# A change to a kernel

A Trainium2 kernel in Tile. Each change is traced through the code before it is run; then its result is given, and at the end why.

## The inputs

From the reference program:

~~~python
kernel_name = 'mk_cond_resid_d2_seqx_r4_e79b26'
~~~

The reference program's inputs, by name, type and shape:

~~~text
x: float32 [2, 1024, 256]
cond_1024: float32 [2, 256]
L0_cond_W_in: float32 [256, 256]
L0_cond_b_in: float32 [256]
L0_cond_Wih0: float32 [768, 256]
L0_cond_Whh0: float32 [768, 256]
L0_cond_bih0: float32 [768]
L0_cond_bhh0: float32 [768]
L0_cond_Wih1: float32 [768, 256]
L0_cond_Whh1: float32 [768, 256]
L0_cond_bih1: float32 [768]
L0_cond_bhh1: float32 [768]
L0_cond_W_out: float32 [256, 256]
L0_cond_b_out: float32 [256]
L0_cond_W_gate: float32 [256, 256]
L0_cond_b_gate: float32 [256]
L1_cond_router_W: float32 [512, 8]
L1_cond_router_bias: float32 [8]
L1_cond_w1: float32 [256, 512]
L1_cond_w3: float32 [256, 512]
L1_cond_w2: float32 [512, 256]
L1_cond_W1e: float32 [8, 256, 256]
L1_cond_W2e: float32 [8, 256, 256]
~~~

## The kernel

This version passes the check below. Parts that the changes do not touch are left out, as marked.

~~~python
from contextlib import ExitStack
import concourse.bass as bass
import concourse.tile as tile
from concourse import mybir
from concourse.masks import make_identity
from concourse._compat import with_exitstack
FP = mybir.dt.float32
BF = mybir.dt.bfloat16
I32 = mybir.dt.int32
F16 = mybir.dt.float16
AF = mybir.ActivationFunctionType
ALU = mybir.AluOpType
AX = mybir.AxisListType
PSUM = bass.MemoryType.PSUM
P = 128
B = 2
T = 1024
D = 256
KD = D // P
N = B * T
HS = 512
KS = HS // P
E = 8
Q = 4
U = D // Q
WIDE = 6 * U + 8
R = P // Q
J = R // B
S = T // J
AHEAD = (64, 44)
LAG = 2
TOL = 2.0**-18
TB = 512
GS = 8
MB = 256
NT = N // P
BIG = 3.0e38
NB = 2 * NT + E - 1
IDS = 8
NW = -(-NB // IDS)
ROWS = 32
EARLY = 2
B_IN, B_OUT, B_GATE, COND, RBIAS = 0, 2, 4, 6, 10
PACKED = 18
@with_exitstack
def gru_moe(ctx, tc, xT, vec, bias, w_in, wih0, whh0, wih1, whh1, w_out, w_gate, router, w1, w3, w2, w1e, w2e, out):
    nc = tc.nc
    const = ctx.enter_context(tc.tile_pool(name="const", bufs=1))
    def weights(src, k, m, name, pool=const):
        t = pool.tile([P, k, m], FP, name=name)
        nc.sync.dma_start(out=t, in_=src.rearrange("(k p) m -> p k m", p=P))
        return t
    def by_sum(ps):
        return ps[:, 0 : 6 * U].rearrange("p (u c) -> p c u", c=6)
    def cols(i):
        return slice(R * i, R * (i + 1))
    vec_sb = const.tile([P, PACKED], FP, name="vec_sb")
    nc.scalar.dma_start(out=vec_sb, in_=vec)
    w_in_sb = weights(w_in, KD, D, "w_in_sb")
    x_sb = const.tile([P, KD, N], FP, name="x_sb")
    xT_v = xT.rearrange("(k p) n -> p k n", p=P)
    def load_x(n0, n):
        nc.sync.dma_start(out=x_sb[:, :, n0 : n0 + n], in_=xT_v[:, :, n0 : n0 + n])
    load_x(0, MB)
    hs1 = const.tile([P, KD, N], FP, name="h1")
    count = const.tile([P, 1], I32, name="count")
    inputs = const.tile([P, S, 4, U], FP, name="inputs")
    room = inputs.rearrange("p s c u -> p s (c u)")
    ident = const.tile([P, P], FP, name="ident")
    make_identity(nc, ident)
    ones = const.tile([P, 1], FP, name="ones")
    nc.vector.memset(ones, 1.0)
    warm = const.tile([P, 1], FP, name="warm")
    nc.scalar.activation(warm, ones, AF.Sigmoid)
    mix_bias = const.tile([P, KD, B], FP, name="mix_bias")
    for k in range(KD):
        nc.vector.tensor_scalar(
            mix_bias[:, k, :],
            vec_sb[:, COND + k * B : COND + (k + 1) * B],
            vec_sb[:, B_IN + k : B_IN + k + 1],
            None,
            ALU.add,
        )
    class Steps:
        def __init__(self, stack, tag, on_pe, rest_of_x):
            def pool(name, **kw):
                return stack.enter_context(tc.tile_pool(name=name + tag, **kw))
            self.gru_only = gru_only = pool("gru_only", bufs=1)
            self.edge = edge = pool("edge", bufs=1)
            self.step_pool = pool("step", bufs=3)
            self.p_step, self.p_work = pool("p_step", bufs=1, space=PSUM), pool("p_work", bufs=4, space=PSUM)
            self.sums, self.rows, self.states, self.starts, self.start_rows = ({} for _ in range(5))
            self.both = [edge.tile([P, 2, 3, U], FP, name=f"both{layer}") for layer in range(2)]
            def load_bias(layer):
                nc.sync.dma_start(out=self.both[layer].rearrange("p i g u -> p (i g u)"), in_=bias[layer])
            load_bias(0)
            wih0_sb = weights(wih0, KD, 3 * D, "wih0_sb", gru_only)
            whh0_sb = weights(whh0, KD, 3 * D, "whh0_sb", gru_only)
            rest_of_x()
            load_bias(1)
            wih1_sb = weights(wih1, KD, 3 * D, "wih1_sb", gru_only)
            whh1_sb = weights(whh1, KD, 3 * D, "whh1_sb", gru_only)
            self.wih, self.whh = (wih0_sb, wih1_sb), (whh0_sb, whh1_sb)
            self.parts, self.sum_bias = {}, {}
            if on_pe:
                self.parted()
            self.mixed_pool = pool("mixed", bufs=2)
        def bank(self, name):
            return self.p_work.tile([P, TB], FP, name=name, tag="work")
        def sum_of_biases(self, layer, less_z=False):
            both = self.both[layer]
            bt = self.sum_bias[layer] = self.gru_only.tile([P, 4, U], FP, name=f"bt{layer}")
            nc.vector.tensor_copy(bt[:, 0, :], both[:, 1, 2, :])
            nc.vector.tensor_tensor(bt[:, 1:3, :], both[:, 0, 0:2, :], both[:, 1, 0:2, :], ALU.add)
            nc.vector.tensor_copy(bt[:, 3, :], both[:, 0, 2, :])
            if less_z:
                nc.vector.tensor_scalar(bt[:, 2, :], bt[:, 2, :], -1.0, None, ALU.mult)
            return bt
        def negate(self, engine, weights_sb, i):
            part = weights_sb.rearrange("p k (q g u) -> p (k q) g u", q=Q, g=3)[:, :, i, :]
            engine.tensor_scalar(part, part, -1.0, None, ALU.mult)
        def parted(self):
            self.picks = self.gru_only.tile([P, Q, R], BF, name="picks")
            nc.gpsimd.memset(self.picks, 0.0)
            for q in range(Q):
                nc.gpsimd.memset(self.picks[32 * q : 32 * q + 3, q, :], 1.0)
            upto = self.gru_only.tile([P, 3], FP, name="upto")
            nc.vector.memset(upto, 0.0)
# ... lines 129 to 131 left out
            only = self.gru_only.tile([P, 3], FP, name="only")
            nc.vector.tensor_copy(only, upto)
            nc.vector.tensor_tensor(only[:, 1:3], upto[:, 1:3], upto[:, 0:2], ALU.subtract)
            for layer in range(2):
                bt = self.sum_of_biases(layer)
                part = self.gru_only.tile([P, 4, U], BF, name=f"part{layer}")
                for i in range(3):
                    rounded = self.edge.tile([P, 4, U], BF, name=f"rounded{layer}{i}")
                    nc.vector.tensor_copy(rounded, bt)
                    if i < 2:
                        rest = self.edge.tile([P, 4, U], FP, name=f"rest{layer}{i}")
                        nc.vector.tensor_tensor(rest, bt, rounded, ALU.subtract)
                        bt = rest
                    if i == 0:
                        nc.vector.tensor_scalar(part, rounded, only[:, 0:1], None, ALU.mult)
                    else:
                        nc.vector.scalar_tensor_tensor(part, rounded, only[:, i : i + 1], part, ALU.mult, ALU.add)
                self.parts[layer] = part
        def mix(self, n0):
            mixed = self.mixed_pool.tile([P, KD, MB], FP, name="mixed")
            def piece(m):
                ps = self.bank("ps_mix")[:, 0:MB]
                def products():
                    for k in range(KD):
                        last = nc.tensor.matmul(
                            out=ps,
                            lhsT=w_in_sb[:, k, m * P : (m + 1) * P],
                            rhs=x_sb[:, k, n0 : n0 + MB],
                            start=(k == 0),
                            stop=(k == KD - 1),
                        )
                    return last
                def rest(b):
                    of = ps.rearrange("p (s b j) -> p s b j", b=B, j=J)
                    to = mixed[:, m, :].rearrange("p (s b j) -> p s b j", b=B, j=J)
                    nc.scalar.activation(to[:, :, b, :], of[:, :, b, :], AF.Tanh, bias=mix_bias[:, m, b : b + 1])
                return products, lambda: rest(0), lambda: rest(1)
            return mixed, [piece(m) for m in range(KD)]
        def times_input(self, layer, out, given, start, given_by_act=False, halves=range(KD)):
            for k in halves:
                for q in range(Q):
                    last = nc.tensor.matmul(
                        out=out[cols(q), :, :],
                        lhsT=given(k),
                        rhs=self.wih[layer][:, k, q * 3 * U : (q + 1) * 3 * U].rearrange("p (g u) -> p g u", g=3),
                        start=start and k == 0,
# ... lines 178 to 180 left out
                    )
            return last
        def begin(self, layer, given):
            ps = self.sums[layer] = self.p_step.tile([P, WIDE], FP, name=f"ps_step{layer}", bufs=2)
            for q in range(Q):
                nc.tensor.matmul(
                    out=by_sum(ps)[cols(q), 0:4, :],
                    lhsT=self.picks[:, q, :],
                    rhs=self.parts[layer],
                    start=True,
                    stop=False,
                    tile_position=(0, 32 * q),
                )
            self.times_input(layer, by_sum(ps)[:, 1:4, :], given, False)
        def add_state(self, layer, given_by_act=False):
            for k in range(KD):
                for q in range(Q):
                    nc.tensor.matmul(
                        out=by_sum(self.sums[layer])[cols(q), 0:3, :],
                        lhsT=self.states[layer][:, k, :],
                        rhs=self.whh[layer][:, k, q * 3 * U : (q + 1) * 3 * U].rearrange("p (g u) -> p g u", g=3),
                        start=False,
                        stop=(k == KD - 1),
                        tile_position=(0, 32 * q),
                        skip_group_check=given_by_act,
                    )
        def finish(self, layer, to):
            ps, h = self.sums[layer], self.rows[layer]
            def new(name, width=U):
                return self.step_pool.tile([P, width], FP, name=f"{name}{layer}")
# ... lines 211 to 213 left out
            nc.scalar.activation(r, sums[:, 1, :], AF.Sigmoid)
            nc.scalar.activation(z, sums[:, 2, :], AF.Sigmoid)
            nc.vector.tensor_tensor(a, sums[:, 0, :], r, ALU.mult)
            nc.vector.tensor_tensor(s, a, sums[:, 3, :], ALU.add)
            nc.scalar.activation(n, s, AF.Tanh)
            nc.vector.tensor_tensor(zh, z, h, ALU.mult)
            nc.vector.scalar_tensor_tensor(zn, z, 1.0, n, ALU.subtract, ALU.mult)
            nc.vector.tensor_tensor(row, zh, zn, ALU.subtract)
            nc.vector.transpose(to, row)
            self.rows[layer], self.states[layer] = row, to
        def finish_scanned(self, layer, to, tick, before_n, after_n, between):
            ps, h = self.sums[layer], self.rows[layer]
            sums = by_sum(ps)
            gates = self.gates[layer][tick % 2]
            nc.scalar.activation(gates[:, :, :, 1], sums[:, 1:3, :], AF.Sigmoid)
            s = ps[:, 4 : 4 + 6 * U : 3]
            nc.vector.tensor_tensor_scan(
                s,
                gates[:, 0, :, :].rearrange("p u i -> p (u i)"),
                ps[:, 0 : 6 * U : 3],
                0.0,
                ALU.mult,
                ALU.add,
            )
            n = self.step_pool.tile([P, U, 2], FP, name=f"n{layer}")
            before_n()
            nc.scalar.activation(n[:, :, 0], s[:, 1 : 2 * U : 2], AF.Tanh, scale=-1.0)
            after_n()
            nc.vector.scalar_tensor_tensor(n[:, :, 1], gates[:, 1, :, 1], 1.0, h, ALU.subtract, ALU.mult)
            between()
            row = self.step_pool.tile([P, U, 2], FP, name=f"row{layer}")
            nc.vector.tensor_tensor_scan(
                row.rearrange("p u i -> p (u i)"),
                gates[:, 1, :, :].rearrange("p u i -> p (u i)"),
                n.rearrange("p u i -> p (u i)"),
                0.0,
                ALU.mult,
                ALU.subtract,
            )
            nc.vector.transpose(to, row[:, :, 1])
            self.rows[layer], self.states[layer] = row[:, :, 1], to
    later = {}
    def load_later():
        for name, src, k, m in (
            ("w_gate", w_gate, KD, D),
            ("w_out", w_out, KD, D),
            ("router", router, 2 * KD, E),
            ("w1", w1, KD, HS),
            ("w3", w3, KD, HS),
            ("w2", w2, KS, D),
            ("w1e", w1e, E * KD, D),
            ("w2e", w2e, E * KD, D),
        ):
            later[name] = weights(src, k, m, name + "_sb")
    dram = ctx.enter_context(tc.tile_pool(name="dram", bufs=1, space=bass.MemoryType.DRAM))
    front = Front(tc, const, dram, room, hs1, x_sb, vec_sb, ident, later)
    with ExitStack() as stack:
        g = Steps(stack, "", on_pe=False, rest_of_x=lambda: load_x(MB, TB - MB))
        g.gates = [
            [g.gru_only.tile([P, 2, U, 2], FP, name=f"gates{layer}{i}") for i in range(2)] for layer in range(2)
        ]
        for pair in g.gates:
            for t in pair:
                nc.gpsimd.memset(t, 0.0)
        for n0 in range(TB, N, TB):
            load_x(n0, TB)
        load_later()
        edge = g.edge
        h0_pool = stack.enter_context(tc.tile_pool(name="h0", bufs=4))
        zero_state = g.gru_only.tile([P, KD, R], FP, name="zero_state")
        nc.vector.memset(zero_state, 0.0)
        zero_row = g.gru_only.tile([P, U], FP, name="zero_row")
        nc.vector.memset(zero_row, 0.0)
        of_state = g.sum_of_biases(0, less_z=True)[:, 0, :].unsqueeze(1).to_broadcast([P, MB // R, U])
        def spread(i):
            nc.vector.tensor_copy(inputs[:, i * (MB // R) : (i + 1) * (MB // R), 0, :], of_state)
        spread(0)
        def input_piece(i):
            ps = g.bank("ps_in")[:, 0 : 3 * U].rearrange("p (c u) -> p c u", c=3)
            def products():
                at = i * R % MB
                mixed = mixes[i * R // MB]
                return g.times_input(0, ps, lambda k: mixed[:, k, at : at + R], True)
            def rest():
                nc.vector.tensor_tensor(inputs[:, i, 1:4, :], ps, g.sum_bias[0][:, 1:4, :], ALU.add)
            return products, rest, lambda: None
        banks = [[g.p_step.tile([P, WIDE], FP, name=f"ps_step{layer}{i}") for i in range(2)] for layer in range(2)]
        zeros = g.gru_only.tile([P, 6 * U], BF, name="zeros")
        nc.vector.memset(zeros, 0.0)
        for bank in (banks[0] + banks[1]) * 3:
            for q in range(Q):
                nc.tensor.matmul(
                    out=bank[cols(q), 0 : 6 * U],
                    lhsT=zeros[:, 0:R],
                    rhs=zeros,
                    start=True,
                    stop=True,
                    tile_position=(0, 32 * q),
                )
        def given(layer, name, end):
            t = edge.tile([P, KD, R], FP, name=f"{name}{layer}")
            nc.gpsimd.memset(t, 0.0)
            for b in range(B):
                nc.vector.tensor_copy(t[:, :, b * J + 1 : (b + 1) * J], end[:, :, b * J : (b + 1) * J - 1])
            return t
        def turned(state, name):
            t = edge.tile([P, U], FP, name=name)
            nc.vector.transpose(t, state.rearrange("p k r -> p (k r)"))
            return t
        def fit(layer):
            off = edge.tile([P, KD, R], FP, name=f"off{layer}")
            nc.vector.tensor_tensor(off, given(layer, "end", g.states[layer]), g.starts[layer], ALU.subtract)
            off = turned(off, f"off_row{layer}")
            most = edge.tile([P, 2], FP, name=f"most{layer}")
            nc.vector.tensor_reduce(most[:, 0:1], off, AX.X, ALU.max, apply_absolute_value=True)
            nc.vector.tensor_reduce(most[:, 1:2], g.start_rows[layer], AX.X, ALU.max, apply_absolute_value=True)
            t = edge.tile([P, 1], FP, name=f"fit{layer}")
            nc.vector.scalar_tensor_tensor(t, most[:, 1:2], TOL, most[:, 0:1], ALU.mult, ALU.is_ge)
            return t
        def position(layer, tick):
            return tick - AHEAD[0] - LAG * layer
        def runs(layer, tick):
            return -AHEAD[layer] <= position(layer, tick) < S
        def prepare(layer, tick):
            if runs(layer, tick):
                return nc.scalar.copy(
                    by_sum(banks[layer][tick % 2])[:, 0:4, :],
                    g.sum_bias[1] if layer else inputs[:, position(0, tick) % S, :, :],
                )
        def feed(tick, halves):
            if halves and runs(1, tick):
                fed = h0[tick - LAG]
                return g.times_input(
                    1, by_sum(banks[1][tick % 2])[:, 1:4, :], lambda k: fed[:, k, :], False, True, halves
                )
        def let_wait(ins, copied):
            if ins is not None and copied is not None:
                sync = mybir.DependencyInfo(mybir.DependencyClass.Sync, mybir.DependencyReason.DATA)
                tc.add_manual_dep(ins.ins, copied.ins.name, sync, reason="the next product adds to it")
        fits, h0 = [], {}
        mixes = {}
        def mix_pieces():
            for i, n0 in enumerate(range(0, N, MB)):
                mixes[i], pieces = g.mix(n0)
                yield from pieces
        def input_pieces():
            for i in range(S):
                yield input_piece(i)
        mixing, making = mix_pieces(), input_pieces()
        def take(pieces, n):
            return [p for _, p in zip(range(n), pieces)]
        def work_of(tick):
            return take(in_turn, 1 if runs(1, tick) else 2)
        def do(pieces, part):
            for piece in pieces:
                last = piece[part]()
            return last if pieces else None
        def pieces_in_turn():
            for _ in range(MB // R, S, MB // R):
                for which in (mixing, making, mixing, *[making] * (MB // R - 1)):
                    yield from take(which, 1)
            yield from making
        for piece in take(mixing, 2):
            for part in piece:
                part()
        g.negate(nc.vector, g.wih[0], 1)
        for piece in take(making, 1):
            for part in piece:
                part()
        g.negate(nc.vector, g.whh[0], 2)
        prepare(0, 0)
        for piece in take(making, 1):
            for part in piece:
                part()
        in_turn = pieces_in_turn()
        places = {}
        def place(tick, where, what):
            places.setdefault((tick, where), []).append(what)
        def placed(tick, where):
            last = None
            for what in places.pop((tick, where), ()):
                last = what()
            return last
        def plan(group):
            first = AHEAD[0] + LAG + (group + 1) * GS
            for i, (m, b) in enumerate((m, b) for m in range(KD) for b in range(B)):
                place(first + i, "product", lambda m=m, b=b: front.products(g.bank, group, m, b))
            for i in range(2 * KD):
                m, half = divmod(i, 2)
                place(first + 2 * m + 2, f"scan{half}", lambda m=m, half=half: front.add_x(group, m, half))
            for i in range(2):
                tile = group * GS * R // P + i
                place(first + 5 + i, "product", lambda tile=tile: front.turn(g.bank, tile))
                place(first + 6 + i, "n0", lambda tile=tile: front.keep(tile))
                place(first + 6 + i, "scan0", lambda tile=tile: front.keep_logits(tile))
            place(first + 7, "end", lambda: front.give(group))
        for group in range(S // GS - 1):
            plan(group)
        g.negate(nc.gpsimd, g.wih[1], 1)
        g.negate(nc.gpsimd, g.whh[1], 2)
        with tc.manual_schedule():
            for tick in range(AHEAD[0] + S + LAG):
                now = [layer for layer in range(2) if runs(layer, tick)]
                for layer in now:
                    if layer not in g.states:
                        g.states[layer], g.rows[layer] = zero_state, zero_row
                    elif position(layer, tick) == 0:
                        g.starts[layer] = g.states[layer] = given(layer, "start", g.states[layer])
                        g.start_rows[layer] = g.rows[layer] = turned(g.starts[layer], f"start_row{layer}")
                work = work_of(tick)
                busy = work or (tick, "product") in places
                copied = []
                for layer in now:
                    g.sums[layer] = banks[layer][tick % 2]
                    g.add_state(layer, True)
                    if layer == 0:
                        last = do(work, 0) or placed(tick, "product")
                        if not busy:
                            feed(tick + 1, [0])
                        to = h0[tick] = h0_pool.tile([P, KD, R], FP, name="h0")
                        g.finish_scanned(
                            0,
                            to,
                            tick,
                            lambda: placed(tick, "n0"),
                            lambda: copied.append(prepare(0, tick + 1)),
                            lambda: (do(work if 1 in now else [], 1), placed(tick, "scan0")),
                        )
                    else:
                        last = feed(tick + 1, range(KD) if busy or 0 not in now else [1])
                        if 0 not in now:
                            placed(tick, "product")
                        to = hs1[:, :, cols(position(1, tick) % S)]
                        g.finish_scanned(
                            1,
                            to,
                            tick,
                            lambda: 0 in now or placed(tick, "n0"),
                            lambda: prepare(1, tick + LAG),
                            lambda: (0 in now or placed(tick, "scan0"), placed(tick, "scan1")),
                        )
                if 1 not in now:
                    do(work, 1)
                    if 0 < tick + 1 < N // MB:
                        spread(tick + 1)
                    elif tick + 1 == N // MB:
                        g.sum_of_biases(1, less_z=True)
                    elif tick == 12:
                        front.prepare(g.bank)
                    prepare(1, tick + LAG)
                    last = feed(tick + 1, range(KD)) or last
                do(work, 2)
                placed(tick, "end")
                if copied:
                    let_wait(last, copied[0])
                for layer in now:
                    if position(layer, tick) == S - 1:
                        fits.append(fit(layer))
            front.all_of(g.bank, S // GS - 1)
            assert not places
        nc.vector.tensor_tensor(fits[0], fits[0], fits[1], ALU.mult)
        ps = g.bank("ps_fit")[:, 0:1]
        nc.tensor.matmul(out=ps[0:1, :], lhsT=fits[0], rhs=ones, start=True, stop=True)
        nc.vector.tensor_copy(count[0:1, :], ps[0:1, :])
    moe(tc, "", front, out)
    n_fit = nc.values_load(count[0:1, 0:1], min_val=0, max_val=P)
    with tc.If(n_fit < P):
        with ExitStack() as stack:
            g = Steps(stack, "_turn", on_pe=True, rest_of_x=lambda: load_x(0, N))
            all_mixed = room[:, 0 : KD * N // D, :].rearrange("p (k s) d -> p k (s d)", k=KD)
            for n0 in range(0, N, MB):
                mixed, pieces = g.mix(n0)
                for piece in pieces:
                    for part in piece:
                        part()
                nc.vector.tensor_copy(all_mixed[:, :, n0 : n0 + MB], mixed)
            turn_rows = [g.edge.tile([P, U], FP, name=f"turn_row{layer}") for layer in range(2)]
            turn_states = [g.edge.tile([P, KD, R], FP, name=f"turn_state{layer}") for layer in range(2)]
            column = g.edge.tile([P, KD, R], FP, name="column")
            for t in (*turn_rows, *turn_states, column):
                nc.vector.memset(t, 0.0)
            with tc.For_i(0, T, 1) as t:
# ... lines 496 to 501 left out
                for layer in range(2):
                    g.rows[layer], g.states[layer] = turn_rows[layer], turn_states[layer]
                    g.begin(layer, lambda k: (column, turn_states[0])[layer][:, k, :])
                    g.add_state(layer)
                    g.finish(layer, turn_states[layer])
                    nc.vector.tensor_copy(turn_rows[layer], g.rows[layer])
# ... lines 508 to 510 left out
            for group in range(S // GS):
                front.all_of(g.bank, group)
        moe(tc, "_turn", front, out)
class Front:
    def __init__(self, tc, const, dram, room, h1, x_sb, vec_sb, ident, later):
        self.tc, self.room, self.h1, self.x1, self.vec_sb, self.ident = tc, room, h1, x_sb, vec_sb, ident
        self.later, self.ps = later, {}
        self.gated_out = const.tile([P, B, KD, D], FP, name="gated_out")
        self.gate = const.tile([P, KD, B], FP, name="gate")
        self.cond_b = const.tile([P, KD, P // R, B, J], FP, name="cond_b")
        self.context = const.tile([P, E], FP, name="context")
        self.logits = const.tile([P, NT, E], FP, name="logits")
        self.base = room[:, 0:NT, :]
        self.given = dram.tile([N, D], FP, name="given")
        self.back = dram.tile([NB * P, D], FP, name="back")
    def prepare(self, bank):
        nc, vec_sb, later = self.tc.nc, self.vec_sb, self.later
        ps = bank("ps_gate")
        of_gate = ps[:, 0 : KD * B].rearrange("p (k b) -> p k b", b=B)
        for m in range(KD):
            for k in range(KD):
                nc.tensor.matmul(
                    out=of_gate[:, m, :],
                    lhsT=later["w_gate"][:, k, m * P : (m + 1) * P],
                    rhs=vec_sb[:, COND + k * B : COND + (k + 1) * B],
                    start=(k == 0),
                    stop=(k == KD - 1),
                )
        for m in range(KD):
            nc.scalar.activation(
                self.gate[:, m, :], of_gate[:, m, :], AF.Sigmoid, bias=vec_sb[:, B_GATE + m : B_GATE + m + 1]
            )
        nc.vector.tensor_scalar(self.gate, self.gate, 1.0, None, ALU.add)
        for b in range(B):
            for k in range(KD):
                nc.vector.tensor_scalar(
                    self.gated_out[:, b, k, :], later["w_out"][:, k, :], self.gate[:, k, b : b + 1], None, ALU.mult
                )
        for k in range(KD):
            for b in range(B):
                i = COND + k * B + b
                nc.vector.tensor_copy(
                    self.cond_b[:, k, :, b, :], vec_sb[:, i : i + 1].unsqueeze(2).to_broadcast([P, P // R, J])
                )
        ps = bank("ps_context")[:, 0:E]
        for k in range(KD):
            nc.tensor.matmul(
                out=ps,
                lhsT=self.cond_b[:, k, :, :, :].rearrange("p s b j -> p (s b j)"),
                rhs=later["router"][:, KD + k, :],
                start=(k == 0),
                stop=(k == KD - 1),
            )
        nc.vector.tensor_copy(self.context, ps)
    def tokens(self, group, m, half=None):
        n0, n = group * GS * R, GS * R
        if half is not None:
            n0, n = n0 + half * n // 2, n // 2
        return self.x1[:, m, n0 : n0 + n], self.ps[group, m][:, n0 - group * GS * R : n0 - group * GS * R + n]
    def products(self, bank, group, m, b):
        nc, n = self.tc.nc, GS * R
        if b == 0:
            self.ps[group, m] = bank("ps_x1")[:, 0:n]
        for k in range(KD):
            last = nc.tensor.matmul(
                out=self.ps[group, m].rearrange("p (s b j) -> p s b j", b=B, j=J)[:, :, b, :],
                lhsT=self.gated_out[:, b, k, m * P : (m + 1) * P],
# ... lines 578 to 580 left out
            )
        return last
    def add_x(self, group, m, half=None):
        x, ps = self.tokens(group, m, half)
        self.tc.nc.vector.scalar_tensor_tensor(x, ps, self.vec_sb[:, B_OUT + m : B_OUT + m + 1], x, ALU.add, ALU.add)
    def turn(self, bank, j):
        nc = self.tc.nc
        ps = self.ps[j] = bank("ps_tok")[:, 0 : D + E]
        for k in range(KD):
            nc.tensor.transpose(ps[:, k * P : (k + 1) * P], self.x1[:, k, j * P : (j + 1) * P], self.ident)
        for k in range(KD):
            last = nc.tensor.matmul(
                out=ps[:, D : D + E],
                lhsT=self.x1[:, k, j * P : (j + 1) * P],
                rhs=self.later["router"][:, k, :],
                start=(k == 0),
                stop=(k == KD - 1),
            )
        return last
    def keep(self, j):
        self.tc.nc.scalar.copy(self.base[:, j, :], self.ps[j][:, 0:D])
    def keep_logits(self, j):
        self.tc.nc.vector.tensor_copy(self.logits[:, j, :], self.ps.pop(j)[:, D : D + E])
    def give(self, group):
        n0, n = group * GS * R, GS * R
        self.tc.nc.sync.dma_start(
            out=self.given[n0 : n0 + n, :].rearrange("(j p) d -> p j d", p=P),
            in_=self.base[:, n0 // P : (n0 + n) // P, :],
        )
    def all_of(self, bank, group):
        for m in range(KD):
            for b in range(B):
                self.products(bank, group, m, b)
            self.add_x(group, m)
        tiles = range(group * GS * R // P, (group + 1) * GS * R // P)
        for j in tiles:
            self.turn(bank, j)
        for j in tiles:
            self.keep(j)
            self.keep_logits(j)
        self.give(group)
@with_exitstack
def moe(ctx, tc, tag, front, out):
    nc = tc.nc
    room, h1, x1, vec_sb, ident = front.room, front.h1, front.x1, front.vec_sb, front.ident
    base, given, back, logits, context = front.base, front.given, front.back, front.logits, front.context
    w1_sb, w3_sb, w2_sb, w1e_sb, w2e_sb = (front.later[name] for name in ("w1", "w3", "w2", "w1e", "w2e"))
    def pool(name, **kw):
        return tc.tile_pool(name=name + tag, **kw)
# ... lines 630 to 632 left out
    p_few = ctx.enter_context(pool("p_few", bufs=1, space=PSUM))
    turns = [room[:, i, :] for i in range(NT, NT + ROWS)]
    fetched = [0]
    def row():
        fetched[0] += 1
        return turns[(fetched[0] - 1) % ROWS]
    more = room[:, NT + ROWS : S, :].rearrange("p (m s) d -> p m (s d)", m=KS - KD)
    def hid(m, n):
        return h1[:, m, n] if m < KD else more[:, m - KD, n]
    def bank(name):
        return p_any.tile([P, TB], FP, name=name, tag="bank")
    few = p_few.tile([P, TB], FP, name="few")
# ... lines 645 to 647 left out
    def ramp(name, columns, step, per_partition=0, dtype=FP):
        t = route.tile([P, columns], I32, name=name + "_i")
        nc.gpsimd.iota(t, pattern=[[step, columns]], base=0, channel_multiplier=per_partition)
        f = route.tile([P, columns], dtype, name=name)
        nc.gpsimd.tensor_copy(f, t)
        return f
    lane = ramp("lane", P, 1, dtype=F16)
# ... lines 655 to 657 left out
    before = route.tile([P, P], BF, name="before")
    nc.gpsimd.memset(before, 1.0)
    nc.gpsimd.affine_select(
        out=before, in_=before, compare_op=ALU.is_gt, fill=0.0, base=0, pattern=[[1, P]], channel_multiplier=-1
    )
    every = route.tile([P, P], BF, name="every")
    nc.gpsimd.memset(every, 1.0)
    running = route.tile([P, E, NT], FP, name="running")
    nc.gpsimd.memset(running, 1.0)
    nc.gpsimd.memset(running[:, :, 0:1], 0.0)
    adding = route.tile([P, E], FP, name="adding")
    nc.gpsimd.memset(adding, 1.0)
    power = route.tile([P, IDS], FP, name="power")
    for i in range(IDS):
        nc.gpsimd.memset(power[:, i : i + 1], float(8**i))
    owner = route.tile([P, NW, IDS], FP, name="owner")
    nc.gpsimd.memset(owner, 0.0)
    def rt(name, *shape, dtype=FP):
        return route.tile([P, *(shape or (NT, E))], dtype, name=name)
    def wide(t):
        return t.to_broadcast([P, NT, E])
# ... lines 679 to 691 left out
        place = rt(f"place{i}")
# ... lines 693 to 696 left out
        one = rt(f"one{i}")
# ... lines 698 to 705 left out
    for to, which in ((ps_all.rearrange("p (e t) -> p e t", e=E), every), (ps_before, before)):
# ... lines 707 to 716 left out
    end = rt("end", E)
# ... lines 718 to 731 left out
    block = rt("block", 2, NT, dtype=I32)
# ... lines 733 to 804 left out
    def shared_hidden(blk):
        n0 = blk * TB
        for m in range(KS):
# ... lines 808 to 817 left out
            sig = wk.tile([P, TB], FP, name="sig")
            nc.scalar.activation(sig, pa, AF.Sigmoid)
            silu = wk.tile([P, TB], FP, name="silu")
# ... lines 821 to 824 left out
    def turned(of, name):
        ps = bank("ps_" + name)[:, 0:D].rearrange("p (k r) -> p k r", k=KD)
        for k in range(KD):
            nc.tensor.transpose(ps[:, k, :], of[:, k * P : (k + 1) * P], ident)
        t = wk.tile([P, KD, P], FP, name=name, bufs=3)
        nc.vector.tensor_copy(t, ps)
        return t
    def product(of, weights_sb, e, name):
        ps = bank("ps_" + name)[:, 0:D]
        for k in range(KD):
            nc.tensor.matmul(
                out=ps,
                lhsT=of[:, k, :],
                rhs=weights_sb[:, bass.ds(e * KD + k, 1), :],
                start=(k == 0),
                stop=(k == KD - 1),
            )
        return ps
# ... lines 843 to 858 left out
    def fetch(i):
        xg = row()
        nc.gpsimd.indirect_dma_start(
            out=xg,
            out_offset=None,
            in_=given[:, :],
            in_offset=bass.IndirectOffsetOnAxis(ap=pick[:, i : i + 1], axis=0),
        )
        xT[i] = turned(xg, "xT")
    def first(i):
        ps = product(xT.pop(i), w1e_sb, owner_of(i), "h")
        he[i] = wk.tile([P, D], FP, name="he", bufs=3)
        nc.scalar.activation(he[i], ps, AF.Gelu)
    def second(i):
        ps = product(hT.pop(i), w2e_sb, owner_of(i), "y")
        y = wk.tile([P, D], FP, name="y", bufs=3)
        nc.scalar.copy(y, ps)
        nc.sync.dma_start(out=back[i * P : (i + 1) * P, :], in_=y)
    def turn(i):
        hT[i] = turned(he.pop(i), "hT")
    for i in range(-3, NB + 1):
        for do, at in ((first, i + 1), (second, i - 1), (turn, i), (fetch, i + 3)):
# ... lines 881 to 884 left out
    for j in range(NT):
        ps = bank("ps_s")[:, 0:D]
# ... lines 887 to 891 left out
        o = wk.tile([P, D], FP, name="o")
# ... lines 893 to 904 left out
def kernel(**inputs):
# ... lines 906 to 909 left out
    def cols(v):
        return v.reshape(-1, P).T
    def quarters(v, order=(0, 1, 2)):
        return v.reshape(-1, 3, Q, U)[:, list(order)].swapaxes(1, 2).reshape(-1, 3 * D)
    def states(v):
        return v.reshape(Q, KD, R, -1).swapaxes(0, 1).reshape(D, -1)
    vec = np.concatenate(
# ... lines 917 to 921 left out
    def wih(i):
        return quarters(a[f"L0_cond_Wih{i}"].T)
    def whh(i):
        return states(quarters(a[f"L0_cond_Whh{i}"].T, (2, 0, 1)))
    bias = np.stack(
        [np.concatenate([quarters(a[f"L0_cond_b{n}{i}"]).reshape(Q, 3 * U) for n in ("ih", "hh")], 1) for i in range(2)]
    )
    given = {
        "xT": a["x"].reshape(B, J, S, D).transpose(3, 2, 0, 1).reshape(D, N),
        "vec": vec,
        "bias": np.repeat(bias, R, axis=1),
        "w_in": a["L0_cond_W_in"].T,
        "wih0": wih(0),
# ... lines 935 to 948 left out
    for name, v in given.items():
        v = np.ascontiguousarray(v)
        arrays[f"in_{name}"] = v
        args.append(nc.dram_tensor(f"in_{name}", v.shape, mybir.dt.from_np(v.dtype), kind="ExternalInput").ap())
    args.append(nc.dram_tensor("out_dram", (N, D), FP, kind="ExternalOutput").ap())
# ... lines 954 to 958 left out
~~~

## The check

Each version is built for the chip and then run in the instruction-level simulator with its race detector on. The run must end, and the outputs must be finite and agree with the reference within bounds. A version can fail by a data race, a semaphore race, a deadlock, NaN or inf, wrong values, a read of memory that it has not written, or a refusal by the build. The simulator fills memory that was never written with NaN and refuses most reads of bytes that still belong to an earlier tile. Tile gives a tile its slot at its first write; tiles of one tag take their slots in the order in which the code first writes them, while other ready work may be reordered; a deadlock over slots is found when the kernel is built.

## Change 1, to the kernel above

~~~diff
--- before.py
+++ after.py
@@ -93,8 +93,8 @@
             self.both = [edge.tile([P, 2, 3, U], FP, name=f"both{layer}") for layer in range(2)]
             def load_bias(layer):
                 nc.sync.dma_start(out=self.both[layer].rearrange("p i g u -> p (i g u)"), in_=bias[layer])
+            wih0_sb = weights(wih0, KD, 3 * D, "wih0_sb", gru_only)
             load_bias(0)
-            wih0_sb = weights(wih0, KD, 3 * D, "wih0_sb", gru_only)
             whh0_sb = weights(whh0, KD, 3 * D, "whh0_sb", gru_only)
             rest_of_x()
             load_bias(1)
@@ -310,6 +310,9 @@
                     stop=True,
                     tile_position=(0, 32 * q),
                 )
+        ahead = [edge.tile([P, KD, B, J + 1], FP, name=f"ahead{layer}") for layer in range(2)]
+        for t in ahead:
+            nc.gpsimd.memset(t, 0.0)
         def given(layer, name, end):
             t = edge.tile([P, KD, R], FP, name=f"{name}{layer}")
             nc.gpsimd.memset(t, 0.0)
@@ -318,12 +321,18 @@
             return t
         def turned(state, name):
             t = edge.tile([P, U], FP, name=name)
-            nc.vector.transpose(t, state.rearrange("p k r -> p (k r)"))
+            nc.vector.transpose(t, state)
             return t
         def fit(layer):
             off = edge.tile([P, KD, R], FP, name=f"off{layer}")
-            nc.vector.tensor_tensor(off, given(layer, "end", g.states[layer]), g.starts[layer], ALU.subtract)
-            off = turned(off, f"off_row{layer}")
+            end = given(layer, "end", g.states[layer])
+            nc.vector.tensor_tensor(
+                off.rearrange("p k (b j) -> p k b j", b=B),
+                end.rearrange("p k (b j) -> p k b j", b=B),
+                g.starts[layer],
+                ALU.subtract,
+            )
+            off = turned(off.rearrange("p k r -> p (k r)"), f"off_row{layer}")
             most = edge.tile([P, 2], FP, name=f"most{layer}")
             nc.vector.tensor_reduce(most[:, 0:1], off, AX.X, ALU.max, apply_absolute_value=True)
             nc.vector.tensor_reduce(most[:, 1:2], g.start_rows[layer], AX.X, ALU.max, apply_absolute_value=True)
@@ -351,10 +360,11 @@
                 sync = mybir.DependencyInfo(mybir.DependencyClass.Sync, mybir.DependencyReason.DATA)
                 tc.add_manual_dep(ins.ins, copied.ins.name, sync, reason="the next product adds to it")
         fits, h0 = [], {}
-        mixes = {}
+        mixes, mixed_pieces = {}, []
         def mix_pieces():
             for i, n0 in enumerate(range(0, N, MB)):
                 mixes[i], pieces = g.mix(n0)
+                mixed_pieces.extend(pieces)
                 yield from pieces
         def input_pieces():
             for i in range(S):
@@ -363,7 +373,16 @@
         def take(pieces, n):
             return [p for _, p in zip(range(n), pieces)]
         def work_of(tick):
-            return take(in_turn, 1 if runs(1, tick) else 2)
+            if runs(1, tick):
+                return take(in_turn, 1)
+            room, pieces = 3 - 2 * ((tick, "product") in places) - ((tick, "end") in places), []
+            while room > 0:
+                new = take(in_turn, 1)
+                if not new:
+                    break
+                pieces += new
+                room -= 2 if new[0] in mixed_pieces else 1
+            return pieces
         def do(pieces, part):
             for piece in pieces:
                 last = piece[part]()
@@ -409,6 +428,13 @@
             place(first + 7, "end", lambda: front.give(group))
         for group in range(S // GS - 1):
             plan(group)
+        for block in range(1, N // MB):
+            place(block - 1, "end", lambda block=block: spread(block))
+        place(N // MB - 1, "end", lambda: g.sum_of_biases(1, less_z=True))
+        for i, (product, end) in enumerate(front.prepare(g.bank)):
+            if product:
+                place(12 + i, "product", product)
+            place(12 + i, "end", end)
         g.negate(nc.gpsimd, g.wih[1], 1)
         g.negate(nc.gpsimd, g.whh[1], 2)
         with tc.manual_schedule():
@@ -418,19 +444,24 @@
                     if layer not in g.states:
                         g.states[layer], g.rows[layer] = zero_state, zero_row
                     elif position(layer, tick) == 0:
-                        g.starts[layer] = g.states[layer] = given(layer, "start", g.states[layer])
+                        g.starts[layer] = g.states[layer] = ahead[layer][:, :, :, 0:J]
                         g.start_rows[layer] = g.rows[layer] = turned(g.starts[layer], f"start_row{layer}")
                 work = work_of(tick)
                 busy = work or (tick, "product") in places
                 copied = []
                 for layer in now:
                     g.sums[layer] = banks[layer][tick % 2]
-                    g.add_state(layer, True)
+                    if g.states[layer] is not zero_state:
+                        g.add_state(layer, True)
                     if layer == 0:
-                        last = do(work, 0) or placed(tick, "product")
+                        last = placed(tick, "product")
+                        last = do(work, 0) or last
                         if not busy:
                             feed(tick + 1, [0])
-                        to = h0[tick] = h0_pool.tile([P, KD, R], FP, name="h0")
+                        to = h0_pool.tile([P, KD, R], FP, name="h0")
+                        if position(0, tick) == -1:
+                            to = ahead[0][:, :, :, 1:]
+                        h0[tick] = to
                         g.finish_scanned(
                             0,
                             to,
@@ -444,6 +475,8 @@
                         if 0 not in now:
                             placed(tick, "product")
                         to = hs1[:, :, cols(position(1, tick) % S)]
+                        if position(1, tick) == -1:
+                            to = ahead[1][:, :, :, 1:]
                         g.finish_scanned(
                             1,
                             to,
@@ -454,12 +487,6 @@
                         )
                 if 1 not in now:
                     do(work, 1)
-                    if 0 < tick + 1 < N // MB:
-                        spread(tick + 1)
-                    elif tick + 1 == N // MB:
-                        g.sum_of_biases(1, less_z=True)
-                    elif tick == 12:
-                        front.prepare(g.bank)
                     prepare(1, tick + LAG)
                     last = feed(tick + 1, range(KD)) or last
                 do(work, 2)
@@ -524,44 +551,55 @@
         self.given = dram.tile([N, D], FP, name="given")
         self.back = dram.tile([NB * P, D], FP, name="back")
     def prepare(self, bank):
-        nc, vec_sb, later = self.tc.nc, self.vec_sb, self.later
-        ps = bank("ps_gate")
-        of_gate = ps[:, 0 : KD * B].rearrange("p (k b) -> p k b", b=B)
-        for m in range(KD):
-            for k in range(KD):
-                nc.tensor.matmul(
-                    out=of_gate[:, m, :],
-                    lhsT=later["w_gate"][:, k, m * P : (m + 1) * P],
-                    rhs=vec_sb[:, COND + k * B : COND + (k + 1) * B],
-                    start=(k == 0),
-                    stop=(k == KD - 1),
+        nc, vec_sb, later, ps = self.tc.nc, self.vec_sb, self.later, {}
+        def gate_sums():
+            ps["gate"] = bank("ps_gate")[:, 0 : KD * B].rearrange("p (k b) -> p k b", b=B)
+            for m in range(KD):
+                for k in range(KD):
+                    last = nc.tensor.matmul(
+                        out=ps["gate"][:, m, :],
+                        lhsT=later["w_gate"][:, k, m * P : (m + 1) * P],
+                        rhs=vec_sb[:, COND + k * B : COND + (k + 1) * B],
+                        start=(k == 0),
+                        stop=(k == KD - 1),
+                    )
+            return last
+        def gates():
+            for m in range(KD):
+                nc.scalar.activation(
+                    self.gate[:, m, :], ps["gate"][:, m, :], AF.Sigmoid, bias=vec_sb[:, B_GATE + m : B_GATE + m + 1]
                 )
-        for m in range(KD):
-            nc.scalar.activation(
-                self.gate[:, m, :], of_gate[:, m, :], AF.Sigmoid, bias=vec_sb[:, B_GATE + m : B_GATE + m + 1]
-            )
-        nc.vector.tensor_scalar(self.gate, self.gate, 1.0, None, ALU.add)
-        for b in range(B):
+            nc.vector.tensor_scalar(self.gate, self.gate, 1.0, None, ALU.add)
+        def weights(b):
             for k in range(KD):
                 nc.vector.tensor_scalar(
                     self.gated_out[:, b, k, :], later["w_out"][:, k, :], self.gate[:, k, b : b + 1], None, ALU.mult
                 )
-        for k in range(KD):
-            for b in range(B):
-                i = COND + k * B + b
-                nc.vector.tensor_copy(
-                    self.cond_b[:, k, :, b, :], vec_sb[:, i : i + 1].unsqueeze(2).to_broadcast([P, P // R, J])
+        def spread():
+            for k in range(KD):
+                for b in range(B):
+                    i = COND + k * B + b
+                    nc.vector.tensor_copy(
+                        self.cond_b[:, k, :, b, :], vec_sb[:, i : i + 1].unsqueeze(2).to_broadcast([P, P // R, J])
+                    )
+        def context_sums():
+            ps["context"] = bank("ps_context")[:, 0:E]
+            for k in range(KD):
+                last = nc.tensor.matmul(
+                    out=ps["context"],
+                    lhsT=self.cond_b[:, k, :, :, :].rearrange("p s b j -> p (s b j)"),
+                    rhs=later["router"][:, KD + k, :],
+                    start=(k == 0),
+                    stop=(k == KD - 1),
                 )
-        ps = bank("ps_context")[:, 0:E]
-        for k in range(KD):
-            nc.tensor.matmul(
-                out=ps,
-                lhsT=self.cond_b[:, k, :, :, :].rearrange("p s b j -> p (s b j)"),
-                rhs=later["router"][:, KD + k, :],
-                start=(k == 0),
-                stop=(k == KD - 1),
-            )
-        nc.vector.tensor_copy(self.context, ps)
+            return last
+        return (
+            (gate_sums, gates),
+            (None, lambda: weights(0)),
+            (None, lambda: weights(1)),
+            (None, spread),
+            (context_sums, lambda: nc.vector.tensor_copy(self.context, ps["context"])),
+        )
     def tokens(self, group, m, half=None):
         n0, n = group * GS * R, GS * R
         if half is not None:
~~~

### Trace

1. The diff, hunk by hunk.
   - Steps: `load_bias(0)` moves behind the `wih0` load on the sync queue.
   - New edge tiles `ahead0/1`, [P,2,2,17], memset to 0 on gpsimd.
   - `turned` no longer rearranges. `fit` uses 4-D views.
   - `mixed_pieces` records the mix pieces, and `work_of` becomes a cost budget.
   - `spread`, `sum_of_biases(1)` and five parts of `front.prepare` go into `places`.
   - In the tick loop, starts come from `ahead`, `add_state` is skipped for `zero_state`, placed products run before work, and position -1 writes into `ahead`. The inline spread/prepare block is removed.
   - `Front.prepare` returns closures. It takes "work" banks in p_work.

2. Load order. `both[0]` and `wih0_sb` are separate tiles. `sum_of_biases(0)` is written after both DMAs, so Tile orders its read behind the bias load. The swap changes timing only.

3. Does `ahead` give the same start state? J is 16. The old `given` put 0 at column 16b and end columns 0..14 after it. The new write fills `[:, :, b, 1:17]` with 16 ends, and `[..., 0:16]` reads 0, end0..end14. These are the same values. Column 0 comes from the memset. Layer 1 reads `h0[63]` as `ahead[0][..., 1:]` at tick 64 in `feed(65, ...)`, and nothing has rewritten it. The index `[:, k, :]` gives [P,2,16], 32 weight columns with steps 17 and 1, for an output of 32 partitions. Each operand has at most three free dimensions, 34/17/1. Whether the builder takes a two-dimensional stationary operand, or a transpose over 2x2x16, is not shown by a printed line. The Trainium skill's SBUF page says later dimensions are just element steps along a partition, which leaves the form encodable.

4. Space. The two `ahead` tiles are 68*4 = 272 bytes each, 544 in all. The two `start` tiles of 256 bytes each go away. Growth is 32 bytes plus padding, so no sum is needed.

5. Is skipping `add_state` safe? `prepare` copies all of sums 0:4 into the bank, and a zero state would add zeros. At tick 0 the bank has been written by `prepare(0, 0)`. At tick 22, layer 1's bank has the copy of tick 20 and the feed of tick 21. The startup matmuls wrote columns 0:384 with stop=True. The values are unchanged, and Tile orders ACT and DVE behind the copy.

6. PSUM work banks. At most three pieces fit a tick (m, m, mix), or one or two with a placed product. p_work has 4 slots, and the readers of each tick's pieces are written before the next tick's products. No slot cycle appears. `let_wait` hangs `last` on the copy of the same tick. That copy needs sums of earlier PE work only, so no cycle arises there.

7. When must each input piece be ready? `finish_scanned` calls `after_n`, which runs `prepare(0, tick + 1)`. It reads `inputs[:, position(0, tick + 1) % S, :, :]`. With position = tick+1-64, the slot is tick+1 for early ticks. While layer 1 is not running, the piece's writer `rest` runs in `if 1 not in now: do(work, 1)`, after `finish_scanned`. So slot t+1 must be produced by tick t-1 at the latest. Before the loop, `take(making, 1)` runs twice and writes slots 0 and 1. `zip(range(n), pieces)` swallows no extra element, because the range ends first.

8. Old schedule: tick 0 takes two pieces, the first mix piece of block 1 and input piece 2. Slot 2 is written in tick 0, one tick before `prepare(0, 2)`. That margin was exactly one tick.

9. New schedule at tick 0. `runs(1, 0)` has position -66, so it is false. `(0, "product")` is absent. `(0, "end")` is present, because `place(block - 1, "end", ...)` with block = 1 registers it before the loop. Room is 3 - 0 - 1 = 2. The first element of `in_turn` comes from `mixing`. `mixed_pieces.extend(pieces)` ran before the yield, so the membership test is true and the cost is 2. Room is 0 and the loop ends. Tick 0 does only the mix piece.

10. Tick 1. `(1, "end")` is present, so room is 2. Input piece 2 costs 1, then the second mix piece costs 2. Products of both are issued. `finish_scanned(0, ...)` then runs `prepare(0, 2)`: position 2-64 = -62, modulo 64 = 2. It copies `inputs[:, 2, :, :]`, all four components, to the bank `banks[0][0]`.
    - Component 0 was written by `spread(0)`, which covers slots 0..7.
    - Components 1:4 of slot 2 have one writer, `nc.vector.tensor_tensor(inputs[:, i, 1:4, :], ...)` with i = 2.
    - That writer runs in `do(work, 1)` of tick 1, after the copy in code order.

11. Could something else order or fill it? `between` in tick 1 gets `work if 1 in now else []`, so it runs nothing. `inputs` is in the const pool with bufs=1 and has no memset. `front.base` aliases slots 0..15 through `room`, but `keep` writes it only from tick 80 on. The block stands under `tc.manual_schedule()`, and Tile would in any case see a later write as write-after-read and keep it behind the copy. So the read meets bytes never written, on every schedule, and it is an ordered access, not a race.

12. Does the lag persist? Tick 2 has room 2 and takes pieces 3 and 4, and tick 2's copy wants slot 3, written only later in tick 2. That is a second unwritten read. Tick 3 takes 5 and 6 and its copy reads slot 4, written in tick 2, so the shortfall heals there. The damage is at ticks 1 and 2.

13. Remaining places. `spread(block)` at tick block-1 precedes its first need at tick 8*block-1. `sum_of_biases(1)` at tick 7 precedes tick 20. The gate parts at ticks 12..16 run product, activation, weights and context in dependency order, well before tick 74. Fit's views match in shape 2x2x16.

14. Weighing. The certain fault is the copy in tick 1, which reads components 1:4 of slot 2 before their first write. The simulator has NaN there, so the symptom could also be named NaN on the way. The root event, met first, is a read of never-written memory. A build refusal over the new 4-D operands is possible but unsupported by any printed line. The forecast is a failure by an unwritten read, with NaN as the nearest alternative naming.

Verdict before the run: it reads memory that it has not written, or goes out of bounds (chance of passing: 4 in 100).

### Result

The version was refused by the build.

~~~text
AssertionError: matmul: the stationary operand (lhsT) lowers to [[68, 128], [17, 2], [1, 16]], which must be a [K, M] pattern with exactly one free dimension (got 3 dims including the partition dim); slice or rearrange lhsT so its free dims merge (the compiler back end: "RHS AP can only have one free dimension")
  line 993, in kernel: gru_moe(tc, *args)
  line 455, in gru_moe: g.add_state(layer, True)
  line 198, in add_state: nc.tensor.matmul(
~~~

## Trying a fix

The build refuses the `lhsT` of `add_state`: [[68, 128], [17, 2], [1, 16]] is partitions, then two free dimensions. The row of `ahead` is 2*2*17 = 68 elements. At position 0 `g.states[layer]` is `ahead[layer][:, :, :, 0:J]`, whose k slice keeps batch step 17 and cannot merge. The end view `[:, :, :, 1:]`, fed to layer 1 as `h0[63]`, has the same form. One contiguous row cannot hold both, since column 16 must be zero in the start and `end[15]` in the end. So ends need plain tiles and starts a pre-zeroed [P, KD, R] tile, filled by shifted copies. Splitting `lhsT` would break the 32-partition output tiles. Steps 9 to 12 also hold: copies at ticks 1 and 2 need input slots 2 and 3, so both are made before the loop here.

~~~diff
--- before.py
+++ after.py
@@ -311,13 +311,15 @@
                     tile_position=(0, 32 * q),
                 )
-        ahead = [edge.tile([P, KD, B, J + 1], FP, name=f"ahead{layer}") for layer in range(2)]
+        ahead = [edge.tile([P, KD, R], FP, name=f"ahead{layer}") for layer in range(2)]
         for t in ahead:
             nc.gpsimd.memset(t, 0.0)
+        def shifted(t, end):
+            for b in range(B):
+                nc.vector.tensor_copy(t[:, :, b * J + 1 : (b + 1) * J], end[:, :, b * J : (b + 1) * J - 1])
+            return t
         def given(layer, name, end):
             t = edge.tile([P, KD, R], FP, name=f"{name}{layer}")
             nc.gpsimd.memset(t, 0.0)
-            for b in range(B):
-                nc.vector.tensor_copy(t[:, :, b * J + 1 : (b + 1) * J], end[:, :, b * J : (b + 1) * J - 1])
-            return t
+            return shifted(t, end)
         def turned(state, name):
             t = edge.tile([P, U], FP, name=name)
@@ -330,5 +332,5 @@
                 off.rearrange("p k (b j) -> p k b j", b=B),
                 end.rearrange("p k (b j) -> p k b j", b=B),
-                g.starts[layer],
+                g.starts[layer].rearrange("p k (b j) -> p k b j", b=B),
                 ALU.subtract,
             )
@@ -402,5 +404,5 @@
         g.negate(nc.vector, g.whh[0], 2)
         prepare(0, 0)
-        for piece in take(making, 1):
+        for piece in take(making, 3):
             for part in piece:
                 part()
@@ -445,6 +447,8 @@
                         g.states[layer], g.rows[layer] = zero_state, zero_row
                     elif position(layer, tick) == 0:
-                        g.starts[layer] = g.states[layer] = ahead[layer][:, :, :, 0:J]
-                        g.start_rows[layer] = g.rows[layer] = turned(g.starts[layer], f"start_row{layer}")
+                        g.starts[layer] = g.states[layer] = shifted(ahead[layer], g.states[layer])
+                        g.start_rows[layer] = g.rows[layer] = turned(
+                            g.starts[layer].rearrange("p k r -> p (k r)"), f"start_row{layer}"
+                        )
                 work = work_of(tick)
                 busy = work or (tick, "product") in places
@@ -459,8 +463,5 @@
                         if not busy:
                             feed(tick + 1, [0])
-                        to = h0_pool.tile([P, KD, R], FP, name="h0")
-                        if position(0, tick) == -1:
-                            to = ahead[0][:, :, :, 1:]
-                        h0[tick] = to
+                        to = h0[tick] = h0_pool.tile([P, KD, R], FP, name="h0")
                         g.finish_scanned(
                             0,
@@ -476,6 +477,4 @@
                             placed(tick, "product")
                         to = hs1[:, :, cols(position(1, tick) % S)]
-                        if position(1, tick) == -1:
-                            to = ahead[1][:, :, :, 1:]
                         g.finish_scanned(
                             1,
~~~

Every state given to TensorE is again 32 contiguous columns, in the form that built before, and each `ahead` tile shrinks to 256 bytes. Slots 1, 2 and 3 are written before tick 0. Recounting the budget, each later slot s is written by tick s - 2, also across ticks 12 and 16, which take no work. The main risk left is the skipped `add_state`: the fed bank of layer 1 is then read without a product that sets `stop`. Chance of passing: 80 in 100.

The patched version passed the check.

The run confirms that the patched version builds and passes; it was not run on a chip. The patch cures both faults, though no run tested the `take(making, 3)` hunk alone. It gives up the direct write of the ends into `ahead`: two `shifted` copies per layer return at position 0, and the memset alone stays ahead. "So ends need plain tiles" is too strong, since a shared row whose `column 16` is zeroed at position 0 would by the code give the right values too: the zero reaches layer 1 only in column 15 of its tick at position -1, and the shift at its position 0 drops that column. The risk that the try names, a bank read without a product that sets `stop`, rests on the left-out lines 178 to 180, which hold the `stop` of `times_input`; the pass shows only that the check accepts the read.

## Why change 1 failed

The deciding rule comes from the message: after slicing, the free dimensions of `lhsT` must merge into one. Before the change `given` built the start state in a `[P, KD, R]` tile, and each k slice of it was one plain run.

The second fault has its own rule: an input slot must be written in an earlier tick than the `prepare` that copies it, because both places that write it, `between` and the `do(work, 1)` after `finish_scanned`, come after `after_n`. The old fixed pace, two pieces a tick and one once layer 1 runs, kept that.

On a chip. The build refuses this version, so no program exists and nothing reaches a chip.

The trace in hindsight. Step 3 had the right place. It formed the operand with "32 weight columns with steps 17 and 1" and then closed on "leaves the form encodable". A general encoding says nothing of what the builder takes as a stationary operand. The row length 17 against the slice 16 showed in the diff that the dimensions cannot merge. Step 3 also named `feed` and passed over `add_state`, which comes first.

Step 14 called a refusal "unsupported" and ranked a run-time fault as met first, though a refusal at build precedes any run.

Step 6 is loose: with a product placed, no tick before 22 takes a piece in this version, since ticks 12 and 16 also hold an "end", leaving room 0.

The unwritten read of steps 9 to 12 follows from the code, but the build stopped before any run could show it. The patched version removes it by making the early input pieces before the loop, so its pass does not show what the read alone would have done.

To carry over. When a change gives a matmul's stationary operand a padded or split layout, write out its [step, count] pairs after slicing and check that the free dimensions merge into one. Do this at every place that passes the tile as `lhsT`, before ranking any run-time fault.
